# A change to a kernel

A Trainium2 kernel in raw Bass. Each change is traced through the code before it is run; then its result is given, and at the end why.

## The inputs

The reference program's inputs, by name, type and shape:

~~~text
r_bottom_mlp_out: float32 [2048, 128]
ids: int32 [2048, 27]
tbl_0: float32 [1000, 128]
tbl_1: float32 [12500, 128]
tbl_2: float32 [1000, 128]
tbl_3: float32 [1000, 128]
tbl_4: float32 [125000, 128]
tbl_5: float32 [1000, 128]
tbl_6: float32 [1250, 128]
tbl_7: float32 [1250, 128]
tbl_8: float32 [1000, 128]
tbl_9: float32 [1250, 128]
tbl_10: float32 [1000, 128]
tbl_11: float32 [12500, 128]
tbl_12: float32 [1000, 128]
tbl_13: float32 [12500, 128]
tbl_14: float32 [1000, 128]
tbl_15: float32 [1250, 128]
tbl_16: float32 [1250, 128]
tbl_17: float32 [1000, 128]
tbl_18: float32 [1000, 128]
tbl_19: float32 [12500, 128]
tbl_20: float32 [1250, 128]
tbl_21: float32 [1250, 128]
tbl_22: float32 [1250, 128]
tbl_23: float32 [12500, 128]
tbl_24: float32 [1000, 128]
tbl_25: float32 [1250, 128]
tbl_26: float32 [1000, 128]
W_top1: float32 [607, 512]
b_top1: float32 [512]
W_top2: float32 [512, 256]
b_top2: float32 [256]
W_top3: float32 [256, 1]
~~~

## The kernel

This version passes the check below.

~~~python
import concourse.bass as bass
from concourse import mybir
from contextlib import ExitStack
BATCH, FEATURES, D = 2048, 27, 128
SMALL_VOCAB = 1000
ONEHOT_TABLES = 11
HALF, TILE = 256, 128
HALVES = BATCH // HALF
FIRST, LAST = 0, HALVES - 1
PAD = 32
GROUP = 4
J = HALF // GROUP
PG = FEATURES - 1
PAIRS = FEATURES * PG // 2
CHUNKS = 3
TRIOS = 8
TRIO_AT = tuple(CHUNKS * u * (u + 1) // 2 for u in range(TRIOS + 1))
REST = 17
CHUNK = TRIO_AT[TRIOS] + REST
H1, H2 = 512, 256
HIGH, LOW = 0, 1
def is_half(i, h):
    return isinstance(i, int) and i == h
def slots(vocabs):
    onehot = [f for f in range(FEATURES) if vocabs[f] == SMALL_VOCAB][:ONEHOT_TABLES]
    gathered = [f for f in range(FEATURES) if f not in onehot]
    return gathered, onehot
def rest_reads():
    at = TRIO_AT[TRIOS]
    return [(0, at, PG - 2, 0, 17), (1, at, PG - 2, 17, 25), (1, at + 8, PG - 1, 0, 9), (2, at, PG - 1, 9, 26)]
def pair_of(c, p):
    for u in range(TRIOS):
        if TRIO_AT[u] <= p < TRIO_AT[u + 1]:
            n, r = CHUNKS * u + c, p - TRIO_AT[u]
            return (n, r) if r <= n else None
    for rc, at, n, a, b in rest_reads():
        if rc == c and at <= p < at + b - a:
            return n, a + p - at
def pair_row(order, n, r):
    a, b = max(order[n + 1], order[r]), min(order[n + 1], order[r])
    return D + a * (a - 1) // 2 + b
def dlrm_tower(nc, bottom, ids, ids_onehot, tables, w_bottom_a, w_pairs, w_bottom_b, b1, w2, b2, w3, scratch, out):
    fp32, fp32r, i32 = mybir.dt.float32, mybir.dt.float32r, mybir.dt.int32
    ALU = mybir.AluOpType
    ACT = mybir.ActivationFunctionType
    gathered, onehot = slots([t.shape[0] for t in tables])
    NG, NO = len(gathered), len(onehot)
    VB = 8
    VP = SMALL_VOCAB // VB
    VP_A = VP // 16 * 16
    FQ = 4
    TQ = (NG + FQ - 1) // FQ
    RAWS = 5
    units = [tuple(range(q, min(q + 2, NO))) for q in range(0, NO, 2)]
    VS = 2
    parts = [(n, v0) for n in range(len(units)) for v0 in range(0, VB, VS)]
    ID_SLOTS = 3
    HOT_SLOTS = 4
    assert len(units) == 6 and len(parts) % HOT_SLOTS == 0 and TQ == 4 and VP <= 128
    plan = ([("hot", 0), ("hot", 1), ("tile", 0, 0), ("hot", 2), ("tile", 0, 1), ("hot", 3), ("tile", 0, 2), ("hot", 4),
             ("tile", 0, 3), ("hot", 5)] + [("tile", 1, u) for u in range(TQ)])
    BUILDS = len(plan)
    BUILD_BANKS, GRAM_BANKS = 2, 4
    banks = [use[1] % BUILD_BANKS if use[0] == "hot" else
             BUILD_BANKS + use[2] % GRAM_BANKS if use[1] == 0 else (use[2] + len(units)) % BUILD_BANKS for use in plan]
    def bank_slots(u):
        return range(u * FQ, min((u + 1) * FQ, NG))
    def nth(*use):
        return plan.index(use)
    HOTS = len(parts)
    HOTS_INSIDE = HOTS - len(units)
    def parts_of(n):
        return [a for a in range(HOTS) if parts[a][0] == n]
    def ends_unit(a):
        return a == parts_of(parts[a][0])[-1]
    def inside_before(a):
        return len([b for b in range(a) if not ends_unit(b)])
    EARLY = 2
    JT = TILE // GROUP
    DUO = GROUP // 2
    STRIP = DUO * PAD
    GB = JT // 4
    GRAMS = 4
    GM = STRIP + DUO * FEATURES - 1
    EB = JT // 2
    GR = (GROUP - 1) * PAD + PG
    M1, M2 = H1 // 128, H2 // 128
    PAIR_READS = TRIOS + len(rest_reads())
    DENSE = M1 + M2 + 1
    def use_1(i, m):
        return m
    def use_2(i, m):
        return use_1(i, M1 + m)
    def use_y(i):
        return use_1(i, M1 + M2)
    ctx = ExitStack()
    with ctx:
        def sb(name, shape, dt):
            return ctx.enter_context(nc.sbuf_tensor(name, shape, dt))
        def sem(name):
            return ctx.enter_context(nc.semaphore(name))
        KIB = 1024
        arena_at = (nc.sbuf_base + 31) // 32 * 32
        arena = sb("arena", [128, 20 * KIB // 4], fp32)
        weight_arena_at = (nc.sbuf_base + 31) // 32 * 32
        weight_arena = sb("weight_arena", [128, 14 * KIB // 4], fp32)
        def in_arena(name, shape, dt, at):
            return nc.alloc_sbuf_tensor_at(name, shape, dt, offset=arena_at + at)
        def in_weight_arena(name, shape, dt, at):
            return nc.alloc_sbuf_tensor_at(name, shape, dt, offset=weight_arena_at + at)
        raw = in_arena("raw", [128, RAWS, VB * D], fp32, 0)
        gram = in_arena("gram", [GM, 2, DUO, PG, JT], fp32, 0)
        gram_end = in_arena("gram_end", [GR, 2, PG, JT], fp32, 0)
        packed = in_arena("packed", [CHUNKS * JT, GROUP, CHUNK], fp32, 13 * KIB // 2)
        pairX = in_arena("pairX", [CHUNK, 2 * GROUP, CHUNKS, JT], fp32, 13 * KIB)
        h2 = in_arena("h2", [128, M2, HALF], fp32, 16 * KIB)
        y = in_arena("y", [1, HALF], fp32, 18 * KIB)
        w1p_raw = in_weight_arena("w1p_raw", [CHUNK, 3, H1], fp32, 0)
        w1b_raw = in_weight_arena("w1b_raw", [128, H1], fp32, 6 * KIB)
        w1b_more = in_weight_arena("w1b_more", [128, H1], fp32, 12 * KIB)
        pairT = in_weight_arena("pairT", [CHUNK, 2, 2 * GROUP, CHUNKS, JT], fp32r, 0)
        h1 = in_weight_arena("h1", [128, M1, HALF], fp32, 6 * KIB)
        embT = sb("embT", [128, HALF, FEATURES], fp32)
        rows = sb("rows", [128, 2, NG * D], fp32)
        idx = sb("idx", [128, BATCH // TILE, FEATURES], i32)
        table = sb("table", [128, NO, 2, VB * D], fp32r)
        id_raw = sb("id_raw", [128, ID_SLOTS, 2, HALF], i32)
        hot = sb("hot", [128, HOT_SLOTS, VS, 2, HALF], fp32r)
        vocab_i = sb("vocab_i", [128, VB], i32)
        vocab = sb("vocab", [128, VB], fp32)
        ident = sb("ident", [128, 128], fp32)
        bot = sb("bot", [128, HALF], fp32)
        botT = sb("botT", [128, 2, HALF], fp32r)
        w1p = sb("w1p", [CHUNK, 2, 3, H1], fp32r)
        w1b = sb("w1b", [128, 2, H1], fp32r)
        w2s = sb("w2s", [128, M1, H2], fp32)
        w3s = sb("w3s", [128, M2], fp32)
        b1s = sb("b1s", [128, M1], fp32)
        b2s = sb("b2s", [128, M2], fp32)
        ps_build = [ctx.enter_context(nc.psum_tensor(f"ps_build{i}", [128, 512], fp32)) for i in range(BUILD_BANKS)]
        ps_gram = [ctx.enter_context(nc.psum_tensor(f"ps_gram{i}", [128, 1024], fp32)) for i in range(2)]
        ps_dense = [ctx.enter_context(nc.psum_tensor(f"ps_dense{i}", [128, 512], fp32)) for i in range(2)]
        consts_made = sem("consts_made")
        weights_in = sem("weights_in")
        idx_in = [sem(f"idx_in{s}") for s in range(2)]
        rows_in = [[sem(f"rows_in{t}_{u}") for u in range(TQ)] for t in range(2)]
        raw_in = [sem(f"raw_in{s}") for s in range(RAWS)]
        id_in = [sem(f"id_in{s}") for s in range(ID_SLOTS)]
        bot_in = sem("bot_in")
        gram_out = sem("gram_out")
        pairs_in = sem("pairs_in")
        table_high = sem("table_high")
        table_low = sem("table_low")
        w1b_added = sem("w1b_added")
        weights_high = sem("weights_high")
        weights_low = sem("weights_low")
        loads_begun = sem("loads_begun")
        gathers_begun = sem("gathers_begun")
        hot_made = sem("hot_made")
        hot_used = sem("hot_used")
        built = sem("built")
        emb_done = sem("emb_done")
        grammed = [sem(f"grammed{b}") for b in range(2)]
        gram_dve = sem("gram_dve")
        gram_act = sem("gram_act")
        densed = sem("densed")
        bot_high = sem("bot_high")
        bot_low = sem("bot_low")
        pair_high = sem("pair_high")
        pair_low = sem("pair_low")
        h1_made = sem("h1_made")
        dense_act = sem("dense_act")
        laid = sem("laid")
        backed = sem("backed")
        pack_dve = sem("pack_dve")
        pack_act = sem("pack_act")
        dve_step = sem("dve_step")
        id_shifted = sem("id_shifted")
        out_done = sem("out_done")
        WEIGHT_LOADS = 7
        TILE_OUT = 16 * GROUP
        def gram_piece(t, b):
            src = gram_banks[b][0:GM, 0:GB * DUO * PG].rearrange("p (g c) -> p c g", g=GB)
            return gram[:, t].rearrange("p k n j -> p (k n) j")[:, :, b * GB:(b + 1) * GB], src
        def end_piece(t, b):
            src = gram_banks[2 * t + b][0:GR, 0:EB * PG].rearrange("p (g n) -> p n g", n=PG)
            return gram_end[:, t, :, b * EB:(b + 1) * EB], src
        gram_banks = [b[:, h * 512:(h + 1) * 512] for b in ps_gram for h in (0, 1)]
        end_banks = [*ps_dense, gram_banks[2], gram_banks[3], *ps_build, gram_banks[0]]
        laid_banks = [[gram_banks[2], gram_banks[3], gram_banks[0]], [*ps_build, gram_banks[0]]]
        back_bank = gram_banks[1]
        def build_at(s):
            return (ps_build + gram_banks)[banks[s]]
        def dense_at(i, w):
            return end_banks[w] if is_half(i, LAST) else ps_dense[w % 2]
        def laid_at(t, u):
            bank = laid_banks[t][u // 4]
            return bank[:, u % 4 * 128:(u % 4 + 1) * 128].rearrange("p (k r) -> p k r", k=GROUP)
        def pack_trio(t, u):
            n = TRIO_AT[u + 1] - TRIO_AT[u]
            return packed[:, :, TRIO_AT[u]:TRIO_AT[u + 1]], laid_at(t, u)[0:CHUNKS * JT, :, 0:n]
        def pack_rest(t, s):
            c, at, n, a, b = rest_reads()[s]
            part = slice(c * JT, (c + 1) * JT)
            return packed[part, :, at:at + b - a], laid_at(t, TRIOS + (n - (PG - 2) != c))[part, :, a:b]
        def pairs_back(t):
            return back_bank[0:CHUNK, 0:GROUP * CHUNKS * JT].rearrange("p (k c j) -> p k c j", k=GROUP, c=CHUNKS)
        def tile_groups(t):
            return slice(t * GROUP, (t + 1) * GROUP)
        block = ctx.enter_context(nc.Block())
        @block.sync
        def _(sp):
            def load_idx(s, t0, t1):
                src = ids.rearrange("(t p) f -> p t f", p=TILE)
                sp.dma_start(idx[:, t0:t1, :], src[:, t0:t1, :]).then_inc(idx_in[s], 16)
            def load_ids(at, n):
                unit = units[n]
                src = ids_onehot[unit[0]:unit[-1] + 1, bass.ds(at, HALF)]
                s = n % ID_SLOTS
                sp.dma_start(id_raw[:, s, 0:len(unit), :],
                             src.unsqueeze(0).broadcast_to([128, len(unit), HALF])).then_inc(id_in[s], 16)
            def load_bottom(at):
                sp.dma_start(bot[:, :], bottom[:, bass.ds(at, HALF)]).then_inc(bot_in, 16)
            def load_table(q):
                src = tables[onehot[q]].rearrange("(p v) d -> p (v d)", v=VB)
                sp.dma_start(raw[0:VP_A, q % RAWS, :], src[0:VP_A, :]).then_inc(raw_in[q % RAWS], 16)
                sp.dma_start(raw[VP_A:VP, q % RAWS, :], src[VP_A:VP, :]).then_inc(raw_in[q % RAWS], 16)
            def store(i, at):
                sp.wait_ge(dense_act, (M2 + 1) * (i + 1))
                sp.sem_inc(loads_begun, 1)
                sp.dma_start(out[bass.ds(at, HALF), :].rearrange("b o -> o b"), y[:, :]).then_inc(out_done, 16)
            def next_ids(i, m, at, n):
                sp.wait_ge(hot_made, HOTS * i + parts_of(m)[-1] + 1)
                sp.sem_inc(loads_begun, 1)
                load_ids(at, n)
            def next_bottom(i, at):
                sp.wait_ge(bot_low, i)
                sp.sem_inc(loads_begun, 1)
                load_bottom(at)
            def write_gram(i, t):
                sp.wait_ge(gram_dve, GRAMS * i + 2 * (t + 1))
                sp.wait_ge(gram_act, GRAMS * i + 2 * (t + 1))
                sp.sem_inc(loads_begun, 1)
                for k in range(GROUP):
                    row = k // DUO * STRIP + k % DUO * FEATURES
                    src = gram[row:row + PG, t, k % DUO, :, :].rearrange("p n j -> p (n j)")
                    sp.dma_start(scratch[t * GROUP + k, :, :, :].rearrange("r n j -> r (n j)"), src).then_inc(gram_out, 16)
            def read_pairs(i):
                sp.wait_ge(gram_out, TILE_OUT * 2 * (i + 1))
                sp.sem_inc(loads_begun, 1)
                for u in range(TRIOS):
                    p, n = TRIO_AT[u], TRIO_AT[u + 1] - TRIO_AT[u]
                    src = scratch[:, 0:n, CHUNKS * u:CHUNKS * (u + 1), :].rearrange("g r n j -> r g (n j)")
                    sp.dma_start(pairX[p:p + n].rearrange("p g c j -> p g (c j)"), src).then_inc(pairs_in, 16)
                for c, p, n, a, b in rest_reads():
                    sp.dma_start(pairX[p:p + b - a, :, c, :],
                                 scratch[:, a:b, n, :].rearrange("g r j -> r g j")).then_inc(pairs_in, 16)
            def half(i, at, more=True):
                next_ids(i, 0, at, 3)
                write_gram(i - 1, 1)
                next_ids(i, 1, at, 4)
                read_pairs(i - 1)
                next_ids(i, 2, at, 5)
                if more:
                    next_ids(i, 3, at + HALF, 0)
                next_bottom(i, at)
                if more:
                    next_ids(i, 4, at + HALF, 1)
                    next_ids(i, 5, at + HALF, 2)
                    write_gram(i, 0)
                store(i - 1, at - HALF)
            load_idx(0, 0, 1)
            load_ids(0, 0)
            load_table(0)
            load_ids(0, 1)
            load_table(1)
            load_table(2)
            load_ids(0, 2)
            load_table(3)
            load_idx(1, 1, BATCH // TILE)
            load_table(4)
            for q in range(RAWS, NO):
                sp.wait_ge(table_low, q - RAWS + 1)
                sp.sem_inc(loads_begun, 1)
                load_table(q)
                if q == 6:
                    next_ids(0, 0, 0, 3)
                if q == 8:
                    next_ids(0, 1, 0, 4)
                if q == 9:
                    next_ids(0, 2, 0, 5)
            load_bottom(0)
            next_ids(0, 3, HALF, 0)
            next_ids(0, 4, HALF, 1)
            next_ids(0, 5, HALF, 2)
            write_gram(0, 0)
            half(1, HALF)
            with sp.Fori(2, LAST) as i:
                half(i, sp.snap(i * HALF))
            half(LAST, LAST * HALF, False)
            store(LAST, LAST * HALF)
            sp.wait_ge(out_done, 16 * HALVES)
        @block.gpsimd
        def _(pool):
            nc.gpsimd.iota(vocab_i[:, :], pattern=[[1, VB]], base=0, channel_multiplier=VB).then_inc(consts_made, 1)
            nc.gpsimd.memset(ident[:, :], 0.0).then_inc(consts_made, 1)
            pool.wait_ge(consts_made, 2)
            nc.gpsimd.affine_select(out=ident[:, :], in_=ident[:, :], compare_op=ALU.not_equal, fill=1.0, base=0,
                                    pattern=[[-1, 128]], channel_multiplier=1).then_inc(consts_made, 1)
            def gather(i, t):
                for u in range(TQ):
                    if i > 0:
                        pool.wait_ge(built, BUILDS * (i - 1) + nth("tile", t, u) + 1)
                    pool.sem_inc(gathers_begun, 1)
                    for s in bank_slots(u):
                        f = gathered[s]
                        nc.gpsimd.indirect_dma_start(
                            rows[:, t, s * D:(s + 1) * D], None, tables[f],
                            bass.IndirectOffsetOnAxis(idx[:, 2 * i + t, f:f + 1], 0)).then_inc(rows_in[t][u], 16)
            pool.wait_ge(idx_in[0], 16)
            gather(0, 0)
            pool.wait_ge(idx_in[1], 16)
            gather(0, 1)
            for i in range(1, HALVES):
                for t in range(2):
                    gather(i, t)
        @block.vector
        def _(dve):
            def low_part(dst, whole, high):
                return nc.vector.tensor_tensor(dst, whole, high.bitcast(fp32), ALU.subtract)
            def split_table(q):
                dve.wait_ge(table_high, q + 1)
                low_part(table[0:VP, q, LOW, :], raw[0:VP, q % RAWS, :], table[0:VP, q, HIGH, :]).then_inc(table_low, 1)
            def make_hot(i, a):
                n, v0 = parts[a]
                w = len(units[n])
                shifted = id_raw[0:VP, n % ID_SLOTS, 0:w, :].bitcast(fp32)
                if v0 == 0:
                    s = n % ID_SLOTS
                    per_half = len(range(s, len(units), ID_SLOTS))
                    dve.wait_ge(id_in[s], 16 * (per_half * i + n // ID_SLOTS + 1))
                    nc.vector.tensor_scalar(shifted, id_raw[0:VP, n % ID_SLOTS, 0:w, :], vocab[0:VP, 0:1], None,
                                            ALU.subtract).then_inc(id_shifted, 1)
                    dve.wait_ge(id_shifted, len(units) * i + n + 1)
                if a >= HOT_SLOTS or not is_half(i, FIRST):
                    h, used = (i, a - HOT_SLOTS) if a >= HOT_SLOTS else (i - 1, a - HOT_SLOTS + HOTS)
                    if ends_unit(used):
                        dve.wait_ge(built, BUILDS * h + nth("hot", parts[used][0]) + 1)
                    else:
                        dve.wait_ge(hot_used, HOTS_INSIDE * h + inside_before(used) + 1)
                for v in range(VS):
                    last = nc.vector.tensor_scalar(hot[0:VP, a % HOT_SLOTS, v, 0:w, :], shifted, float(v0 + v), None,
                                                   ALU.is_equal)
                last.then_inc(hot_made, 1)
            def empty_gram(i, t):
                if t == 0 and not is_half(i, FIRST):
                    dve.wait_ge(gram_out, TILE_OUT * 2 * i)
                if is_half(i, LAST):
                    dve.wait_ge(grammed[0], GRAMS * LAST + t + 1)
                    nc.vector.tensor_copy(*end_piece(t, 0)).then_inc(gram_dve, 1)
                else:
                    for n in range(2):
                        dve.wait_ge(grammed[0], GRAMS * i + 2 * t + n + 1)
                        nc.vector.tensor_copy(*gram_piece(t, 2 * n + 0)).then_inc(gram_dve, 1)
            def bottom_low(i):
                dve.wait_ge(bot_high, i + 1)
                low_part(botT[:, LOW, :], bot[:, :], botT[:, HIGH, :]).then_inc(bot_low, 1)
            def pairs_low(i, t):
                dve.wait_ge(pair_high, 2 * i + t + 1)
                g = tile_groups(t)
                whole = pairs_back(t) if is_half(i, LAST) else pairX[:, g]
                low_part(pairT[:, LOW, g], whole, pairT[:, HIGH, g]).then_inc(pair_low, 1)
            def pack(t):
                dve.wait_ge(laid, 3 * t + 1)
                for u in range(0, TRIOS // 2):
                    nc.vector.tensor_copy(*pack_trio(t, u))
                dve.wait_ge(laid, 3 * t + 3)
                nc.vector.tensor_copy(*pack_rest(t, 1))
                nc.vector.tensor_copy(*pack_rest(t, 2)).then_inc(pack_dve, 1)
            def add_w1b():
                dve.wait_ge(weights_in, 16 * WEIGHT_LOADS)
                nc.vector.tensor_tensor(w1b_raw[:, :], w1b_raw[:, :], w1b_more[:, :], ALU.add).then_inc(w1b_added, 1)
            def split_weights():
                dve.wait_ge(weights_high, 1)
                low_part(w1p[:, LOW, :, :], w1p_raw[:, :, :], w1p[:, HIGH, :, :]).then_inc(weights_low, 1)
                dve.wait_ge(weights_high, 2)
                low_part(w1b[:, LOW, :], w1b_raw[:, :], w1b[:, HIGH, :]).then_inc(weights_low, 1)
            def half(i, more=True):
                for a in range(HOT_SLOTS, HOTS):
                    make_hot(i, a)
                    if a == HOT_SLOTS + 1:
                        bottom_low(i - 1)
                    if is_half(i, FIRST + 1) and a == HOTS - 4:
                        add_w1b()
                if is_half(i, FIRST + 1):
                    split_weights()
                for t in range(2):
                    pairs_low(i - 1, t)
                if more:
                    grams(i)
            def grams(i):
                for t in range(2):
                    empty_gram(i, t)
                    make_hot(i + 1, 2 * t)
                    make_hot(i + 1, 2 * t + 1)
            dve.wait_ge(consts_made, 1)
            nc.vector.tensor_copy(vocab[:, :], vocab_i[:, :]).then_inc(dve_step, 1)
            dve.wait_ge(dve_step, 1)
            for n, unit in enumerate(units):
                for a in parts_of(n):
                    make_hot(FIRST, a)
                for q in unit:
                    split_table(q)
            grams(FIRST)
            half(1)
            with dve.Fori(2, LAST) as i:
                half(i)
            half(LAST, False)
            empty_gram(LAST, 0)
            pack(0)
            pairs_low(LAST, 0)
            bottom_low(LAST)
            empty_gram(LAST, 1)
            pack(1)
            pairs_low(LAST, 1)
        @block.scalar
        def _(act):
            def load_weights():
                for dst, src in ((w1b_raw[:, :], w_bottom_a), (w1b_more[:, :], w_bottom_b),
                                 (w1p_raw[:, :, :], w_pairs.rearrange("(c p) h -> p c h", c=CHUNKS)),
                                 (w2s[:, :, :], w2.rearrange("(c p) h -> p c h", p=128)),
                                 (w3s[:, :], w3), (b1s[:, :], b1), (b2s[:, :], b2)):
                    act.dma_start(dst, src).then_inc(weights_in, 16)
            def split_table(q):
                act.wait_ge(raw_in[q % RAWS], 32 * (q // RAWS + 1))
                nc.scalar.copy(table[0:VP, q, HIGH, :], raw[0:VP, q % RAWS, :]).then_inc(table_high, 1)
            def split_weights(n):
                if n == 1:
                    act.wait_ge(weights_in, 16 * WEIGHT_LOADS)
                    nc.scalar.copy(w1p[:, HIGH, :, :], w1p_raw[:, :, :]).then_inc(weights_high, 1)
                if n == 3:
                    act.wait_ge(w1b_added, 1)
                    nc.scalar.copy(w1b[:, HIGH, :], w1b_raw[:, :]).then_inc(weights_high, 1)
                if n == 4:
                    act.wait_ge(weights_low, 2)
            def emb_hot(i, p):
                s = nth("hot", p)
                act.wait_ge(built, BUILDS * i + s + 1)
                n = len(units[p])
                src = build_at(s)[:, 0:n * HALF].rearrange("p (q b) -> p b q", q=n)
                f = NG + units[p][0]
                nc.scalar.copy(embT[:, :, f:f + n], src).then_inc(emb_done, 1)
            def emb_tile(i, t, u):
                s = nth("tile", t, u)
                n = len(bank_slots(u))
                act.wait_ge(built, BUILDS * i + s + 1)
                src = build_at(s)[:, 0:n * 128].rearrange("p (f b) -> p b f", f=n)
                nc.scalar.copy(embT[:, t * TILE:(t + 1) * TILE, u * FQ:u * FQ + n], src).then_inc(emb_done, 1)
            def empty_gram(i, t):
                if t == 0 and not is_half(i, FIRST):
                    act.wait_ge(gram_out, TILE_OUT * 2 * i)
                if is_half(i, LAST):
                    act.wait_ge(grammed[1], GRAMS * LAST + t + 1)
                    nc.scalar.copy(*end_piece(t, 1)).then_inc(gram_act, 1)
                else:
                    for n in range(2):
                        act.wait_ge(grammed[1], GRAMS * i + 2 * t + n + 1)
                        nc.scalar.copy(*gram_piece(t, 2 * n + 1)).then_inc(gram_act, 1)
            def bottom_high(i):
                act.wait_ge(bot_in, 16 * (i + 1))
                nc.scalar.copy(botT[:, HIGH, :], bot[:, :]).then_inc(bot_high, 1)
            def pairs_high(i, t):
                g = tile_groups(t)
                if is_half(i, LAST):
                    act.wait_ge(backed, t + 1)
                    whole = pairs_back(t)
                else:
                    act.wait_ge(pairs_in, 16 * PAIR_READS * (i + 1))
                    whole = pairX[:, g]
                nc.scalar.copy(pairT[:, HIGH, g], whole).then_inc(pair_high, 1)
            def pack(t):
                act.wait_ge(laid, 3 * t + 2)
                for u in range(TRIOS // 2, TRIOS):
                    nc.scalar.copy(*pack_trio(t, u))
                act.wait_ge(laid, 3 * t + 3)
                nc.scalar.copy(*pack_rest(t, 0))
                nc.scalar.copy(*pack_rest(t, 3)).then_inc(pack_act, 1)
            def layer1(i, m):
                w = use_1(i, m)
                act.wait_ge(densed, DENSE * i + w + 1)
                bank = dense_at(i, w)[:, 0:HALF]
                nc.scalar.activation(h1[:, m, :], bank, ACT.Relu, bias=b1s[:, m:m + 1]).then_inc(h1_made, 1)
            def layer2(i, m):
                w = use_2(i, m)
                act.wait_ge(densed, DENSE * i + w + 1)
                nc.scalar.activation(h2[:, m, :], dense_at(i, w)[:, 0:HALF], ACT.Relu,
                                     bias=b2s[:, m:m + 1]).then_inc(dense_act, 1)
            def layer3(i):
                w = use_y(i)
                act.wait_ge(densed, DENSE * i + w + 1)
                if not is_half(i, FIRST):
                    act.wait_ge(out_done, 16 * i)
                bank = dense_at(i, w)[0:1, 0:HALF]
                nc.scalar.copy(y[:, :].rearrange("p (t j k) -> p t k j", t=2, k=GROUP),
                               bank.rearrange("p (t k j) -> p t k j", t=2, k=GROUP)).then_inc(dense_act, 1)
            def features(i, dense=None):
                for use in plan[0:BUILDS - TQ + EARLY]:
                    if use[0] == "hot":
                        emb_hot(i, use[1])
                        if is_half(i, FIRST + 1):
                            split_weights(use[1])
                    else:
                        emb_tile(i, use[1], use[2])
                    if use == ("hot", 0) and dense is not None:
                        bottom_high(dense)
            def first_tile(i, dense=None):
                if dense is not None:
                    for t in range(2):
                        pairs_high(dense, t)
                empty_gram(i, 0)
            def second_rows(i, dense=None):
                if dense is not None:
                    layer1(dense, 0)
                    layer1(dense, 1)
                emb_tile(i, 1, 2)
                if dense is not None:
                    layer1(dense, 2)
                    layer1(dense, 3)
                    layer2(dense, 0)
                    layer2(dense, 1)
                if is_half(i, LAST):
                    bottom_high(LAST)
                    pack(0)
                    pairs_high(LAST, 0)
                emb_tile(i, 1, 3)
                if dense is not None:
                    layer3(dense)
            def half(i, dense):
                features(i, dense)
                first_tile(i, dense)
                second_rows(i, dense)
                empty_gram(i, 1)
            for q in range(4):
                split_table(q)
            emb_hot(FIRST, 0)
            split_table(4)
            split_table(5)
            emb_hot(FIRST, 1)
            emb_tile(FIRST, 0, 0)
            split_table(6)
            split_table(7)
            emb_hot(FIRST, 2)
            emb_tile(FIRST, 0, 1)
            split_table(8)
            split_table(9)
            load_weights()
            emb_hot(FIRST, 3)
            emb_tile(FIRST, 0, 2)
            split_table(10)
            emb_hot(FIRST, 4)
            emb_tile(FIRST, 0, 3)
            emb_hot(FIRST, 5)
            for u in range(EARLY):
                emb_tile(FIRST, 1, u)
            first_tile(FIRST)
            second_rows(FIRST)
            empty_gram(FIRST, 1)
            half(1, 0)
            with act.Fori(2, LAST) as i:
                half(i, i - 1)
            half(LAST, LAST - 1)
            pack(1)
            pairs_high(LAST, 1)
            for m in range(M1):
                layer1(LAST, m)
            for m in range(M2):
                layer2(LAST, m)
            layer3(LAST)
        @block.tensor
        def _(pe):
            def build_bank(i, s):
                same = [n for n in range(BUILDS) if banks[n] == banks[s]]
                if s > same[0]:
                    pe.wait_ge(emb_done, BUILDS * i + same[same.index(s) - 1] + 1)
                elif not is_half(i, FIRST):
                    pe.wait_ge(emb_done, BUILDS * (i - 1) + same[-1] + 1)
                    if banks[s] >= BUILD_BANKS:
                        pe.wait_ge(gram_dve, GRAMS * i)
                        pe.wait_ge(gram_act, GRAMS * i)
                return build_at(s)
            def dense_bank(i, w):
                if is_half(i, LAST):
                    if w < 2:
                        pe.wait_ge(dense_act, (M2 + 1) * i - w)
                elif w < 2:
                    if not is_half(i, FIRST):
                        pe.wait_ge(dense_act, (M2 + 1) * i - w)
                elif w < 2 + M1:
                    pe.wait_ge(h1_made, M1 * i + w - 1)
                else:
                    pe.wait_ge(dense_act, (M2 + 1) * i + 1)
                return dense_at(i, w)
            def onehot_unit(i, n):
                s = nth("hot", n)
                bank = build_bank(i, s)
                for a in parts_of(n):
                    v0 = parts[a][1]
                    if is_half(i, FIRST) and v0 == 0:
                        pe.wait_ge(table_low, units[n][-1] + 1)
                    pe.wait_ge(hot_made, HOTS * i + a + 1)
                    for q in range(len(units[n])):
                        for v in range(VS):
                            row = (v0 + v) * D
                            for bits in (HIGH, LOW):
                                last = nc.tensor.matmul(bank[:, q * HALF:(q + 1) * HALF],
                                                        table[0:VP, units[n][q], bits, row:row + D],
                                                        hot[0:VP, a % HOT_SLOTS, v, q, :],
                                                        start=(v0 == v == q == bits == 0),
                                                        stop=(v0 == VB - VS and v == VS - 1 and bits == LOW),
                                                        skip_group_check=True)
                    last.then_inc(built if ends_unit(a) else hot_used, 1)
            def transpose_tile(i, t, u):
                pe.wait_ge(rows_in[t][u], 16 * len(bank_slots(u)) * (i + 1))
                bank = build_bank(i, nth("tile", t, u))
                for f, s in enumerate(bank_slots(u)):
                    last = nc.tensor.transpose(bank[:, f * 128:(f + 1) * 128], rows[:, t, s * D:(s + 1) * D], ident[:, :])
                last.then_inc(built, 1)
            def pair_products(i, t):
                pe.wait_ge(emb_done, BUILDS * i + (BUILDS if t else BUILDS - TQ))
                for b in range(4):
                    if t == 1 and b % 2 == 0:
                        pe.wait_ge(gram_dve, GRAMS * i + b // 2 + 1)
                    if t == 1 and b % 2 == 1:
                        pe.wait_ge(gram_act, GRAMS * i + b // 2 + 1)
                    for g in range(GB):
                        for q in range(2):
                            at = t * TILE + (b * GB + g) * GROUP + q * DUO
                            x = embT[:, at:at + DUO, :]
                            last = nc.tensor.matmul(
                                gram_banks[b][STRIP * q:STRIP * q + GM - STRIP, g * DUO * PG:(g + 1) * DUO * PG],
                                x.rearrange("p k g -> p (k g)")[:, 0:GM - STRIP], x[:, :, 1:FEATURES],
                                start=True, stop=True, tile_position=(0, STRIP * q))
                    last.then_inc(grammed[b % 2], 1)
            def end_products(t):
                pe.wait_ge(emb_done, BUILDS * LAST + (BUILDS if t else BUILDS - TQ))
                for b in range(2):
                    for g in range(EB):
                        for k in range(GROUP):
                            x = embT[:, t * TILE + (b * EB + g) * GROUP + k, :]
                            last = nc.tensor.matmul(gram_banks[2 * t + b][PAD * k:PAD * k + PG, g * PG:(g + 1) * PG],
                                                    x[:, 0:PG], x[:, 1:FEATURES], start=True, stop=True,
                                                    tile_position=(0, PAD * k))
                    last.then_inc(grammed[b], 1)
            def split_product(bank, w, x, first=False, end=False):
                for m, (a, b) in enumerate(((HIGH, HIGH), (HIGH, LOW), (LOW, HIGH))):
                    last = nc.tensor.matmul(bank, w(a), x(b), start=(first and m == 0), stop=(end and m == 2))
                return last
            def layer1_bottom(i, m):
                if m == 0:
                    pe.wait_ge(bot_low, i + 1)
                if m == 0 and is_half(i, FIRST):
                    pe.wait_ge(weights_low, 2)
                split_product(dense_bank(i, use_1(i, m))[:, 0:HALF], lambda a: w1b[:, a, m * 128:(m + 1) * 128],
                              lambda b: botT[:, b, :], first=True)
            def layer1_pairs(i, m):
                if m == 0:
                    pe.wait_ge(pair_low, 2 * (i + 1))
                bank = dense_at(i, use_1(i, m))[:, 0:HALF].rearrange("p (g j) -> p g j", j=JT)
                for c in range(CHUNKS):
                    last = split_product(bank, lambda a: w1p[:, a, c, m * 128:(m + 1) * 128],
                                         lambda b: pairT[:, b, :, c, :], end=(c == CHUNKS - 1))
                last.then_inc(densed, 1)
            def layer2(i, m, chunks=range(M1)):
                w = use_2(i, m)
                bank = dense_bank(i, w) if 0 in chunks else dense_at(i, w)
                cols = slice(m * 128, (m + 1) * 128)
                for c in chunks:
                    if m == 0:
                        pe.wait_ge(h1_made, M1 * i + c + 1)
                    last = nc.tensor.matmul(bank[:, 0:HALF], w2s[:, c, cols], h1[:, c, :], start=(c == 0), stop=(c == M1 - 1))
                if M1 - 1 in chunks:
                    last.then_inc(densed, 1)
            def layer3(i):
                bank = dense_bank(i, use_y(i))
                for c in range(M2):
                    pe.wait_ge(dense_act, (M2 + 1) * i + c + 1)
                    last = nc.tensor.matmul(bank[0:1, 0:HALF], w3s[:, c:c + 1], h2[:, c, :],
                                            start=(c == 0), stop=(c == M2 - 1))
                last.then_inc(densed, 1)
            def relayout(t):
                pe.wait_ge(gram_dve, GRAMS * LAST + t + 1)
                pe.wait_ge(gram_act, GRAMS * LAST + t + 1)
                for b in range(3):
                    for u in range(4 * b, min(4 * (b + 1), TRIOS + 2)):
                        n = CHUNKS * u if u < TRIOS else PG - 2 - (u - TRIOS)
                        rows_u = gram_end[:, t, n:min(n + CHUNKS, PG), :].rearrange("p n j -> p (n j)")
                        m = rows_u.shape[1]
                        last = nc.tensor.transpose(laid_banks[t][b][0:m, u % 4 * 128:u % 4 * 128 + GR], rows_u,
                                                   ident[0:GR, 0:GR])
                    last.then_inc(laid, 1)
            def pairs_home(t):
                pe.wait_ge(pack_dve, t + 1)
                pe.wait_ge(pack_act, t + 1)
                if t == 1:
                    pe.wait_ge(pair_low, 2 * LAST + 1)
                m = CHUNKS * JT
                for k in range(GROUP):
                    last = nc.tensor.transpose(back_bank[0:CHUNK, k * m:(k + 1) * m], packed[:, k, :], ident[0:m, 0:m])
                last.then_inc(backed, 1)
            def features(i):
                for use in plan[0:BUILDS - TQ + EARLY]:
                    if use[0] == "hot":
                        onehot_unit(i, use[1])
                    else:
                        transpose_tile(i, use[1], use[2])
            def first_tile(i):
                if is_half(i, LAST):
                    end_products(0)
                else:
                    pair_products(i, 0)
            def second_rows(i, dense=None):
                if dense is not None:
                    for m in (0, 1):
                        layer1_bottom(dense, m)
                        layer1_pairs(dense, m)
                transpose_tile(i, 1, 2)
                if dense is not None:
                    for m in (2, 3):
                        layer1_bottom(dense, m)
                        layer1_pairs(dense, m)
                    for m in range(M2):
                        layer2(dense, m)
                if is_half(i, LAST):
                    relayout(0)
                    pairs_home(0)
                transpose_tile(i, 1, 3)
                if dense is not None:
                    layer3(dense)
            def second_tile(i):
                if is_half(i, LAST):
                    end_products(1)
                else:
                    pair_products(i, 1)
            def half(i, dense):
                features(i)
                first_tile(i)
                second_rows(i, dense)
                second_tile(i)
            pe.wait_ge(consts_made, 3)
            features(FIRST)
            first_tile(FIRST)
            second_rows(FIRST)
            second_tile(FIRST)
            half(1, 0)
            with pe.Fori(2, LAST) as i:
                half(i, i - 1)
            half(LAST, LAST - 1)
            layer1_bottom(LAST, 0)
            layer1_bottom(LAST, 1)
            relayout(1)
            layer1_bottom(LAST, 2)
            layer1_bottom(LAST, 3)
            pairs_home(1)
            for m in range(M1):
                layer1_pairs(LAST, m)
            for chunks in (range(M1 - 1), [M1 - 1]):
                for m in range(M2):
                    layer2(LAST, m, chunks)
            layer3(LAST)
def kernel(**inputs):
    import numpy as _np
    import concourse.bacc as _bacc
    from concourse import mybir as _mybir
    from concourse.bass_utils import run_bass_kernel_spmd as _run
    nc = _bacc.Bacc("TRN2", target_bir_lowering=False, num_devices=1, dynamic_dma_scratch_size=4096)
    tables = [_np.asarray(inputs[f"tbl_{f}"]) for f in range(FEATURES)]
    ids = _np.asarray(inputs["ids"])
    w1 = _np.asarray(inputs["W_top1"])
    gathered, onehot = slots([t.shape[0] for t in tables])
    bottom = _np.asarray(inputs["r_bottom_mlp_out"])
    by_tile = bottom.reshape(2 * HALVES, TILE // GROUP, GROUP, D).transpose(3, 0, 2, 1).reshape(D, BATCH)
    w_pairs = _np.zeros((3, CHUNK, H1), w1.dtype)
    for c in range(CHUNKS):
        for p in range(CHUNK):
            if pair_of(c, p) is not None:
                w_pairs[c, p] = w1[pair_row(gathered + onehot, *pair_of(c, p))]
    layouts = {
        "bottom": by_tile,
        "ids": ids,
        "ids_onehot": ids[:, onehot].T,
        "w_bottom_a": w1[0:D],
        "w_pairs": w_pairs.reshape(3 * CHUNK, H1),
        "w_bottom_b": w1[D + PAIRS:],
        "b1": _np.asarray(inputs["b_top1"]).reshape(H1 // 128, 128).T,
        "w2": _np.asarray(inputs["W_top2"]),
        "b2": _np.asarray(inputs["b_top2"]).reshape(H2 // 128, 128).T,
        "w3": _np.asarray(inputs["W_top3"]).reshape(H2 // 128, 128).T,
    }
    arrays, args = {}, {}
    def operand(name, a):
        a = _np.ascontiguousarray(a)
        arrays[name + "_dram"] = a
        return nc.dram_tensor(name + "_dram", a.shape, _mybir.dt.from_np(a.dtype), kind="ExternalInput").ap()
    for name, a in layouts.items():
        args[name] = operand(name, a)
    args["tables"] = [operand(f"tbl_{f}", t) for f, t in enumerate(tables)]
    args["scratch"] = nc.dram_tensor("gram_dram", (2 * GROUP, PG, PG, TILE // GROUP), _mybir.dt.float32, kind="Internal").ap()
    args["out"] = nc.dram_tensor("y_dram", (BATCH, 1), _mybir.dt.float32, kind="ExternalOutput").ap()
    dlrm_tower(nc, **args)
    r = _run(nc, [arrays], core_ids=[0])
    return r.results[0]["y_dram"]
~~~

## The check

Each version is built for the chip and then run in the instruction-level simulator with its race detector on. The run must end, and the outputs must be finite and agree with the reference within bounds. A version can fail by a data race, a semaphore race, a deadlock, NaN or inf, wrong values, a read of memory that it has not written, or a refusal by the build. The simulator fills memory that was never written with NaN and refuses most reads of bytes that still belong to an earlier tile.

## Change 1, to the kernel above

~~~diff
--- before.py
+++ after.py
@@ -103,7 +103,7 @@
         arena_at = (nc.sbuf_base + 31) // 32 * 32
         arena = sb("arena", [128, 20 * KIB // 4], fp32)
         weight_arena_at = (nc.sbuf_base + 31) // 32 * 32
-        weight_arena = sb("weight_arena", [128, 14 * KIB // 4], fp32)
+        weight_arena = sb("weight_arena", [128, 18 * KIB // 4], fp32)
         def in_arena(name, shape, dt, at):
             return nc.alloc_sbuf_tensor_at(name, shape, dt, offset=arena_at + at)
         def in_weight_arena(name, shape, dt, at):
@@ -120,9 +120,11 @@
         w1b_more = in_weight_arena("w1b_more", [128, H1], fp32, 12 * KIB)
         pairT = in_weight_arena("pairT", [CHUNK, 2, 2 * GROUP, CHUNKS, JT], fp32r, 0)
         h1 = in_weight_arena("h1", [128, M1, HALF], fp32, 6 * KIB)
+        h1_parts = in_weight_arena("h1_parts", [128, 2, M1, HALF], fp32r, 10 * KIB)
+        w2_raw = in_weight_arena("w2_raw", [128, M1, H2], fp32, 8 * KIB)
         embT = sb("embT", [128, HALF, FEATURES], fp32)
         rows = sb("rows", [128, 2, NG * D], fp32)
-        idx = sb("idx", [128, BATCH // TILE, FEATURES], i32)
+        idx = sb("idx", [128, BATCH // TILE, NG], i32)
         table = sb("table", [128, NO, 2, VB * D], fp32r)
         id_raw = sb("id_raw", [128, ID_SLOTS, 2, HALF], i32)
         hot = sb("hot", [128, HOT_SLOTS, VS, 2, HALF], fp32r)
@@ -133,7 +135,7 @@
         botT = sb("botT", [128, 2, HALF], fp32r)
         w1p = sb("w1p", [CHUNK, 2, 3, H1], fp32r)
         w1b = sb("w1b", [128, 2, H1], fp32r)
-        w2s = sb("w2s", [128, M1, H2], fp32)
+        w2s = sb("w2s", [128, 2, M1, H2], fp32r)
         w3s = sb("w3s", [128, M2], fp32)
         b1s = sb("b1s", [128, M1], fp32)
         b2s = sb("b2s", [128, M2], fp32)
@@ -169,6 +171,8 @@
         pair_high = sem("pair_high")
         pair_low = sem("pair_low")
         h1_made = sem("h1_made")
+        h1_high = sem("h1_high")
+        h1_low = sem("h1_low")
         dense_act = sem("dense_act")
         laid = sem("laid")
         backed = sem("backed")
@@ -316,7 +320,7 @@
                         f = gathered[s]
                         nc.gpsimd.indirect_dma_start(
                             rows[:, t, s * D:(s + 1) * D], None, tables[f],
-                            bass.IndirectOffsetOnAxis(idx[:, 2 * i + t, f:f + 1], 0)).then_inc(rows_in[t][u], 16)
+                            bass.IndirectOffsetOnAxis(idx[:, 2 * i + t, s:s + 1], 0)).then_inc(rows_in[t][u], 16)
             pool.wait_ge(idx_in[0], 16)
             gather(0, 0)
             pool.wait_ge(idx_in[1], 16)
@@ -385,6 +389,11 @@
                 low_part(w1p[:, LOW, :, :], w1p_raw[:, :, :], w1p[:, HIGH, :, :]).then_inc(weights_low, 1)
                 dve.wait_ge(weights_high, 2)
                 low_part(w1b[:, LOW, :], w1b_raw[:, :], w1b[:, HIGH, :]).then_inc(weights_low, 1)
+                dve.wait_ge(weights_high, 3)
+                low_part(w2s[:, LOW, :, :], w2_raw[:, :, :], w2s[:, HIGH, :, :]).then_inc(weights_low, 1)
+            def layer1_low(i, m):
+                dve.wait_ge(h1_high, M1 * i + m + 1)
+                low_part(h1_parts[:, LOW, m, :], h1[:, m, :], h1_parts[:, HIGH, m, :]).then_inc(h1_low, 1)
             def half(i, more=True):
                 for a in range(HOT_SLOTS, HOTS):
                     make_hot(i, a)
@@ -397,12 +406,15 @@
                 for t in range(2):
                     pairs_low(i - 1, t)
                 if more:
-                    grams(i)
-            def grams(i):
+                    grams(i, i - 1)
+            def grams(i, dense=None):
                 for t in range(2):
                     empty_gram(i, t)
-                    make_hot(i + 1, 2 * t)
-                    make_hot(i + 1, 2 * t + 1)
+                    for a in (2 * t, 2 * t + 1):
+                        if t == 0 and dense is not None:
+                            layer1_low(dense, 2 * a)
+                            layer1_low(dense, 2 * a + 1)
+                        make_hot(i + 1, a)
             dve.wait_ge(consts_made, 1)
             nc.vector.tensor_copy(vocab[:, :], vocab_i[:, :]).then_inc(dve_step, 1)
             dve.wait_ge(dve_step, 1)
@@ -417,18 +429,22 @@
                 half(i)
             half(LAST, False)
             empty_gram(LAST, 0)
+            for m in range(M1):
+                layer1_low(LAST - 1, m)
             pack(0)
             pairs_low(LAST, 0)
             bottom_low(LAST)
             empty_gram(LAST, 1)
             pack(1)
             pairs_low(LAST, 1)
+            for m in range(M1):
+                layer1_low(LAST, m)
         @block.scalar
         def _(act):
             def load_weights():
                 for dst, src in ((w1b_raw[:, :], w_bottom_a), (w1b_more[:, :], w_bottom_b),
                                  (w1p_raw[:, :, :], w_pairs.rearrange("(c p) h -> p c h", c=CHUNKS)),
-                                 (w2s[:, :, :], w2.rearrange("(c p) h -> p c h", p=128)),
+                                 (w2_raw[:, :, :], w2.rearrange("(c p) h -> p c h", p=128)),
                                  (w3s[:, :], w3), (b1s[:, :], b1), (b2s[:, :], b2)):
                     act.dma_start(dst, src).then_inc(weights_in, 16)
             def split_table(q):
@@ -441,8 +457,9 @@
                 if n == 3:
                     act.wait_ge(w1b_added, 1)
                     nc.scalar.copy(w1b[:, HIGH, :], w1b_raw[:, :]).then_inc(weights_high, 1)
+                    nc.scalar.copy(w2s[:, HIGH, :, :], w2_raw[:, :, :]).then_inc(weights_high, 1)
                 if n == 4:
-                    act.wait_ge(weights_low, 2)
+                    act.wait_ge(weights_low, 3)
             def emb_hot(i, p):
                 s = nth("hot", p)
                 act.wait_ge(built, BUILDS * i + s + 1)
@@ -490,6 +507,8 @@
                 act.wait_ge(densed, DENSE * i + w + 1)
                 bank = dense_at(i, w)[:, 0:HALF]
                 nc.scalar.activation(h1[:, m, :], bank, ACT.Relu, bias=b1s[:, m:m + 1]).then_inc(h1_made, 1)
+                act.wait_ge(h1_made, M1 * i + m + 1)
+                nc.scalar.copy(h1_parts[:, HIGH, m, :], h1[:, m, :]).then_inc(h1_high, 1)
             def layer2(i, m):
                 w = use_2(i, m)
                 act.wait_ge(densed, DENSE * i + w + 1)
@@ -526,20 +545,20 @@
                 if dense is not None:
                     layer1(dense, 2)
                     layer1(dense, 3)
-                    layer2(dense, 0)
-                    layer2(dense, 1)
                 if is_half(i, LAST):
                     bottom_high(LAST)
                     pack(0)
                     pairs_high(LAST, 0)
                 emb_tile(i, 1, 3)
                 if dense is not None:
-                    layer3(dense)
+                    layer2(dense, 0)
+                    layer2(dense, 1)
             def half(i, dense):
                 features(i, dense)
                 first_tile(i, dense)
                 second_rows(i, dense)
                 empty_gram(i, 1)
+                layer3(dense)
             for q in range(4):
                 split_table(q)
             emb_hot(FIRST, 0)
@@ -659,7 +678,7 @@
                 if m == 0:
                     pe.wait_ge(bot_low, i + 1)
                 if m == 0 and is_half(i, FIRST):
-                    pe.wait_ge(weights_low, 2)
+                    pe.wait_ge(weights_low, 3)
                 split_product(dense_bank(i, use_1(i, m))[:, 0:HALF], lambda a: w1b[:, a, m * 128:(m + 1) * 128],
                               lambda b: botT[:, b, :], first=True)
             def layer1_pairs(i, m):
@@ -676,8 +695,9 @@
                 cols = slice(m * 128, (m + 1) * 128)
                 for c in chunks:
                     if m == 0:
-                        pe.wait_ge(h1_made, M1 * i + c + 1)
-                    last = nc.tensor.matmul(bank[:, 0:HALF], w2s[:, c, cols], h1[:, c, :], start=(c == 0), stop=(c == M1 - 1))
+                        pe.wait_ge(h1_low, M1 * i + c + 1)
+                    last = split_product(bank[:, 0:HALF], lambda a: w2s[:, a, c, cols], lambda b: h1_parts[:, b, c, :],
+                                         first=(c == 0), end=(c == M1 - 1))
                 if M1 - 1 in chunks:
                     last.then_inc(densed, 1)
             def layer3(i):
@@ -728,14 +748,13 @@
                     for m in (2, 3):
                         layer1_bottom(dense, m)
                         layer1_pairs(dense, m)
-                    for m in range(M2):
-                        layer2(dense, m)
                 if is_half(i, LAST):
                     relayout(0)
                     pairs_home(0)
                 transpose_tile(i, 1, 3)
                 if dense is not None:
-                    layer3(dense)
+                    for m in range(M2):
+                        layer2(dense, m)
             def second_tile(i):
                 if is_half(i, LAST):
                     end_products(1)
@@ -746,6 +765,7 @@
                 first_tile(i)
                 second_rows(i, dense)
                 second_tile(i)
+                layer3(dense)
             pe.wait_ge(consts_made, 3)
             features(FIRST)
             first_tile(FIRST)
@@ -786,7 +806,7 @@
                 w_pairs[c, p] = w1[pair_row(gathered + onehot, *pair_of(c, p))]
     layouts = {
         "bottom": by_tile,
-        "ids": ids,
+        "ids": ids[:, gathered],
         "ids_onehot": ids[:, onehot].T,
         "w_bottom_a": w1[0:D],
         "w_pairs": w_pairs.reshape(3 * CHUNK, H1),
~~~

### Trace

1. The hunks in order.
- `weight_arena` grows from 14 to 18 KiB.
- `h1_parts` (fp32r, at 10 KiB) and `w2_raw` (at 8 KiB) are new arena views.
- `idx` has NG columns instead of 27.
- `w2s` gets a HIGH/LOW axis and becomes fp32r.
- Semaphores `h1_high` and `h1_low` are new.
- `gather` indexes `idx` by slot `s`.
- The vector engine splits w2, adds `layer1_low`, and interleaves it in `grams` and the tail.
- The scalar engine loads `w2_raw`, copies w2 HIGH, waits `weights_low` 3, copies h1 HIGH, and moves layer 2 behind `emb_tile(i,1,3)` and layer 3 behind `empty_gram(i,1)`.
- The tensor engine waits `weights_low` 3, uses `split_product` in layer 2, and moves layers 2 and 3 the same way.
- The host passes `ids[:, gathered]`.

2. Space, bytes per partition after the change:
- arena 20480, weight_arena 18432, embT 27648, rows 16384 (NG = 16), idx 16·16·4 = 1024: 83968.
- table 11·2·1024·4 = 90112, id_raw 6144, hot 16384: 196608.
- vocab pair 64, ident 512, bot 1024, botT 2048, w1p 12288, w1b 4096: 216640.
- w2s 2·4·256·4 = 8192, and three small tensors padded to 96: 224928.

The Trainium skill's SBUF page gives 224 KiB active, 229376, less the DMA scratch. The kernel sets that scratch to 4096, leaving 225280. Margin: 352 bytes. With the old 1728-byte idx the total would be 225632, so the idx shrink is what makes it fit. Any small base reservation must stay under 352, which the printed lines do not show. A residual risk stays here.

3. Arena views. w1p_raw and pairT are 0–6 KiB. w1b_raw is 6–8, w2_raw 8–12 and w1b_more 12–14. h1 is 6–10, h1_parts 10–18: HIGH 10–14, LOW 14–18. The three raw weights do not overlap each other, and everything ends at 18. Can h1 or h1_parts land before raw weights are consumed? The first `layer1(0,0)` on scalar follows features(1), where `n == 4` waits `weights_low` 3. That third increment is the vector read of w2_raw; the first two cover w1p_raw and w1b_raw, and `w1b_added` precedes them for w1b_more. The vector LOW write waits `h1_high`, later still. Closed.

4. Does the weight phase cycle? In half 1 scalar at hot 3 waits `w1b_added`, issued after `a == 20`. `make_hot(1,20)` needs part 16 used, so the tensor engine must run hot 4 in bank 0, which needs hot 2 emptied. Scalar did that before hot 3. Vector parts 21 to 23 need at most built(hot 4). Then `split_weights` waits `weights_high` 1, 2, 3, and scalar issues 2 and 3 back to back without a wait on vector between them. Scalar's wait for 3 lows sits after `emb_hot(1,4)`, while vector needs nothing beyond built(hot 4). No cycle. All increments of `weights_high` are from one in-order engine.

5. Producers for new reads. w2_raw is DMA-filled, and `weights_in` 112 is waited by scalar at n = 1 and vector in `add_w1b`. w2s HIGH is read by vector after `weights_high` 3 and by the tensor engine after `weights_low` 3, implying both. h1 is read by scalar's copy after `h1_made` M1·i+m+1, a needed same-engine wait, present. Vector reads h1 and HIGH after `h1_high`. The tensor engine waits `h1_low` M1·i+c+1 at m = 0; m = 1 follows on the same queue, and in the LAST split [3] again starts with m = 0.

6. Reuse of h1 and h1_parts. `layer1(i+1,0)` on scalar waits `densed` of a group that the tensor engine issues after layer2(i), which waited all four `h1_low`. So the vector read of h1 is done. The matmul reads of h1_parts precede that group, and the Trainium skill's TensorE page says matmuls complete in program order. Vector's next LOW write is behind `h1_high`. Closed.

7. Counts for lows: grams(1..6) supply dense 0..5, the LAST tail line supplies LAST-1 = 6, the final loop supplies 7. The sum is 32, matching M1·8. `layer1_low(dense, 2 * a)` with a = 0, 1 gives 0,1,2,3.

8. Steady half i, wait cycle? Tensor order: products 0, layer 1 m 0,1, transpose(1,2), m 2,3, transpose(1,3), layer 2, products 1, layer 3. Scalar has the matching order. Vector: empty_gram(i,0), lows 0,1, `make_hot(i+1,0)`, lows 2,3, `make_hot(i+1,1)`, then empty_gram(i,1). Could `make_hot(i+1,0)` hang layer 2? Its ids come from `next_ids(i,3,...)`, gated on hot_made of unit 3 in half i, before the store on sync; its slot needs part 20 of half i, used in features. It proceeds. Lows 2,3 need only layer 1, which the tensor engine issued before waiting on `h1_low`. Products 1 need the gram_dve increments of tile 0, already made.

9. The moved layer 3 delays `store(i-1)`, the last item in sync's half. Layer 3 of dense i-1 waits `out_done` 16·(i-1), met by stores of earlier halves. Scalar's empty_gram(i,1) needs products 1, and those need no later sync work. `write_gram(i,1)` comes after the store, as before, and its consumers are in half i+1. No cycle.

10. Dense banks. w = 4 waits `h1_made` M1·i+3, freeing bank 0 of w = 2; w = 5 waits +4; w = 6 waits `dense_act` 3i+1. Next dense w = 0 waits 3i', the layer 3 copy, and w = 1 waits 3i'-1, layer 2 m = 1. The scalar order of dense_act is still layer 2 twice, then layer 3. Does the copy inserted in layer1 disturb it? It touches only SBUF. Closed.

11. LAST half. The tensor engine finishes layer 1 of half 6, then relayout(0) and pairs_home(0). Vector does four lows before pack(0), and scalar supplies all four `h1_high` before `bottom_high(LAST)` and pack(0). So pack proceeds. botT and pairT overwrites follow scalar's wait on densed for m = 3. Layer 2 and layer 3 of half 6 use ps_dense only; `layer1_bottom(LAST,0)` waits dense_act 21, issued by scalar's layer 3 before pack(1). In the tail the lows follow `pairs_low(LAST,1)`, which `layer1_pairs` needs first. Closed.

12. Values and legality. `split_product` has first at c = 0 and end at c = 3, with both operands fp32r, 256 columns, one bank. The two interleaved LAST groups use ps_build0 and ps_build1. Both vector inputs start at partition 0. Host `ids[:, gathered]` gives column s = gathered[s]; `f` still picks the table, so rows match. `ids_onehot` still takes the full array.

13. Weighing: no race, cycle or wrong index found. The riskiest access is the write of h1_parts over w2_raw and w1b_more, closed by `act.wait_ge(weights_low, 3)`. The remaining doubt is the 352-byte space margin. The forecast is a pass.

Verdict before the run: it passes the check (chance of passing: 88 in 100).

### Result

The version passed the check. It also gave the right result on a Trainium2 chip.

## Why change 1 passed

A near version read memory that it had not written, or went out of bounds:

~~~text
RuntimeError: Attempt to read data for sbuf tensor h1_60 (id: 19) accessed memory that's potentially conflicting with
  - h1_parts_61 (line 110, 
~~~

From that version to this one:

~~~diff
--- before.py
+++ after.py
@@ -104,5 +104,5 @@
         arena = sb("arena", [128, 20 * KIB // 4], fp32)
         weight_arena_at = (nc.sbuf_base + 31) // 32 * 32
-        weight_arena = sb("weight_arena", [128, 14 * KIB // 4], fp32)
+        weight_arena = sb("weight_arena", [128, 18 * KIB // 4], fp32)
         def in_arena(name, shape, dt, at):
             return nc.alloc_sbuf_tensor_at(name, shape, dt, offset=arena_at + at)
@@ -121,9 +121,9 @@
         pairT = in_weight_arena("pairT", [CHUNK, 2, 2 * GROUP, CHUNKS, JT], fp32r, 0)
         h1 = in_weight_arena("h1", [128, M1, HALF], fp32, 6 * KIB)
-        h1_parts = in_weight_arena("h1_parts", [128, 2, M1, HALF], fp32r, 6 * KIB)
+        h1_parts = in_weight_arena("h1_parts", [128, 2, M1, HALF], fp32r, 10 * KIB)
         w2_raw = in_weight_arena("w2_raw", [128, M1, H2], fp32, 8 * KIB)
         embT = sb("embT", [128, HALF, FEATURES], fp32)
         rows = sb("rows", [128, 2, NG * D], fp32)
-        idx = sb("idx", [128, BATCH // TILE, FEATURES], i32)
+        idx = sb("idx", [128, BATCH // TILE, NG], i32)
         table = sb("table", [128, NO, 2, VB * D], fp32r)
         id_raw = sb("id_raw", [128, ID_SLOTS, 2, HALF], i32)
@@ -321,5 +321,5 @@
                         nc.gpsimd.indirect_dma_start(
                             rows[:, t, s * D:(s + 1) * D], None, tables[f],
-                            bass.IndirectOffsetOnAxis(idx[:, 2 * i + t, f:f + 1], 0)).then_inc(rows_in[t][u], 16)
+                            bass.IndirectOffsetOnAxis(idx[:, 2 * i + t, s:s + 1], 0)).then_inc(rows_in[t][u], 16)
             pool.wait_ge(idx_in[0], 16)
             gather(0, 0)
@@ -807,5 +807,5 @@
     layouts = {
         "bottom": by_tile,
-        "ids": ids,
+        "ids": ids[:, gathered],
         "ids_onehot": ids[:, onehot].T,
         "w_bottom_a": w1[0:D],
~~~

The easiest break is the split of layer 1's output. `low_part(h1_parts[:, LOW, m, :], h1[:, m, :], h1_parts[:, HIGH, m, :])` needs the full fp32 value after `nc.scalar.copy(h1_parts[:, HIGH, m, :], h1[:, m, :])` has written the high part. `h1` takes 6 to 10 KiB of the weight arena; `h1_parts` at `10 * KIB` takes 10 to 18 KiB, so both survive, and the 18 KiB arena contains them.

In the near version `h1_parts` began at `6 * KIB`, so its HIGH half lay exactly on `h1`. The message names a read of `h1_60` conflicting with `h1_parts_61`. It does not name the instruction; likely it is the vector read after the copy. Executed without the refusal, that subtraction would take the high part from itself and lose the low term (not run).

The rule comes from the message and the offsets in the code: most reads through one name are refused where another name's write now owns the bytes.

The extra 4 KiB fits because `idx` has NG columns: 224928 bytes are counted against 225280. With the old width it would be 225632. The wider views also cover `w2_raw` and `w1b_more`; `act.wait_ge(weights_low, 3)` keeps their first write behind the last raw read.

The trace in hindsight. The forecast was right. Step 3 decided it: "h1 is 6–10, h1_parts 10–18" is the separation that the near version lacked, and the same step closes the overlay on the raw weights. Step 5 adds the write and read order. Recounted: the 224928-byte total and 352-byte margin, 32 `h1_low` increments, part 20 for `make_hot(i+1,0)`, `dense_act` 21, and banks `ps_build0` and `ps_build1` for the last layer 2. Step 2 left the unprinted base reservation open; the build and the run settle that it fits. Step 13 ranked the overlay on the weights above the overlay on `h1`; both are closed by its earlier steps.

To carry over. When a value is split into high and low parts in a hand-placed arena, check that the whole value's byte range stays disjoint from both parts until the low subtraction has read it, and add up the space that this separation costs.
